# A change to a kernel

A Trainium2 kernel in raw Bass. Each change is traced through the code before it is run; then its result is given, and at the end why.

## The inputs

From the reference program:

~~~python
kernel_name = 'mk_conv_attn_hybrid_d4_conv_nchw128_r4_6cc230'
~~~

The reference program's inputs, by name, type and shape:

~~~text
x: float32 [32, 32, 16, 16]
L0_conv_g: float32 [32]
L0_conv_w_qkv: float32 [384, 32]
L0_conv_mem_kv: float32 [2, 4, 32, 4]
L0_conv_w_out: float32 [32, 128]
L0_conv_b_out: float32 [32]
L1_conv_weight_comp: float32 [32, 169]
L1_conv_kpe: float32 [1, 1, 51, 51]
L2_attn_v_matrix: float32 [4, 8, 1, 32, 32]
L2_attn_q_matrix: float32 [4, 8, 1, 32, 32]
L2_ffn_router_w: float32 [32, 8]
L2_ffn_router_b: float32 [8]
L2_ffn_expert_w: float32 [8, 32, 32]
L2_ffn_expert_b: float32 [8, 32]
L3_attn_Wq: float32 [32, 32]
L3_attn_bq: float32 [32]
L3_attn_Wk: float32 [32, 32]
L3_attn_bk: float32 [32]
L3_attn_Wv: float32 [32, 32]
L3_attn_bv: float32 [32]
L3_attn_Wu: float32 [32, 64]
L3_attn_bu: float32 [64]
L3_attn_pos_w: float32 [1023]
L3_attn_ln_gamma: float32 [64]
L3_attn_ln_beta: float32 [64]
L3_attn_Wf: float32 [64, 32]
L3_attn_bf: float32 [32]
L3_ffn_ffn_w1: float32 [33, 19, 32, 128]
L3_ffn_ffn_b1: float32 [33, 19, 128]
L3_ffn_ffn_w2: float32 [33, 19, 128, 32]
L3_ffn_ffn_b2: float32 [33, 19, 32]
L3_ffn_wq: float32 [33, 19, 32, 32]
L3_ffn_wk: float32 [33, 19, 32, 32]
L3_ffn_wv: float32 [33, 19, 32, 32]
L3_ffn_wo: float32 [33, 19, 32, 32]
L3_ffn_attn_mask: bool [33, 19]
L3_ffn_ffn_mask: bool [33, 19]
~~~

## The kernel

This version passes the check below. Parts that the changes do not touch are left out, as marked.

~~~python
import concourse.bass as bass
import numpy as np
from concourse import mybir
from contextlib import ExitStack
F32 = mybir.dt.float32
BF16 = mybir.dt.bfloat16
I32 = mybir.dt.int32
ALU = mybir.AluOpType
ACT = mybir.ActivationFunctionType
AXX = mybir.AxisListType.X
B, C, H, W = 32, 32, 16, 16
N = H * W
J, G = 4, 8
S = N // 128
COLS = G * N
CH = 512
NCH = COLS // CH
# ... lines 18 to 27 left out
E = 8
AH, AHD = 4, 8
NB, NOPS, HID = 33, 19, 128
EARLY = 128 + 2 * 23 * W + 384 + C + MEM + 128 + MEM + 2 + CONV_P ** 2
LASTING = 3 * 128 + AH * 32 + 32 + E + J + E + 2 * C + 9 + 7 * 128 + J * E + NOPS + NB + 1 + AH
TOP, SPAN = 64, 8192
EPS_GN, EPS_T, EPS_A = 1e-5, 1e-5, 1e-3
# ... lines 35 to 38 left out
        mm = pe.matmul(m.ps[32 * q:32 * q + 32, bank, 0:NQ], m.gather[:, g, :],
                       sq[:, g * N + q * NQ:g * N + (q + 1) * NQ], start=first, stop=final)
    return mm
SPREAD_SETS = ((0, 0, G // 2), (4, G // 2, G))
BANKS_FREE = NCH // 2
# ... lines 44 to 47 left out
    for bank, g0, g1 in SPREAD_SETS:
# ... lines 49 to 54 left out
def spread_chunk(m, k):
    bank, g0, g1 = SPREAD_SETS[k // BANKS_FREE]
# ... lines 57 to 60 left out
def keep_busy(pe, m, bank, n, what=None):
    t = m.lasting if what is None else what
    for _ in range(n):
        pe.matmul(m.ps[:, bank, :], t[:, 0:128], t[:, 0:CH], start=True, stop=True)
def token_norm(m, sem, name, parts, outs, eps, mean_w, gamma=None, ready=None):
# ... lines 66 to 75 left out
    ps = m.ps
# ... lines 77 to 86 left out
        for half in range(2):
# ... lines 88 to 94 left out
        for half in range(2):
# ... lines 96 to 101 left out
    def run_dve(dve, first=None):
        for k in range(NCH):
# ... lines 104 to 106 left out
            for i in range(n):
                dve.tensor_tensor(ch(outs[i], k), ch(parts[i], k), ps[:, MEAN_BANK[k], :], ALU.subtract).then_inc(centred, 1)
        for half in range(2):
            dve.wait_ge(std_ready, half + 1)
            dve.reciprocal(m.rstd[:, half * NQ:(half + 1) * NQ],
# ... lines 112 to 140 left out
    norm = Mem()
    norm.pe, norm.dve, norm.act, norm.done = run_pe, run_dve, run_act, scaled
    norm.shifted = shifted
    return norm
def linear_attention(nc, m, sem, d):
    ps = m.ps
# ... lines 147 to 198 left out
    def rows_of(j):
        return slice(32 * j, 32 * j + 32)
    def tokens(u):
        return slice(u * 128, (u + 1) * 128)
# ... lines 203 to 211 left out
    with nc.Block() as block:
        @block.tensor
        def _(pe):
# ... lines 215 to 302 left out
            pe.transpose(ps[:, 4, 0:64].bitcast(BF16), m.kparts[:, :, :].rearrange("p j r -> p (j r)"),
                         m.identb[:, :]).then_inc(turned, 1)
# ... lines 305 to 343 left out
        def _(dve):
            own = sem("la_dve")
            for g in range(G):
                c = slice(g * N, (g + 1) * N)
                dve.tensor_scalar(m.z[:, c], m.x[:, c], m.bag[:, 2 * g:2 * g + 1], m.inv8[:, g:g + 1],
                                  ALU.subtract, ALU.mult).then_inc(z_made, 1)
            dve.wait_ge(z_made, G)
            for g in range(BY_ACT, G):
                c = slice(g * N, (g + 1) * N)
                dve.tensor_tensor(m.tmpB[:, c], m.z[:, c], m.z[:, c], ALU.mult).then_inc(squared_v, 1)
            dve.wait_ge(m.early_loaded, 16)
            dve.tensor_reduce(m.small[:, 0:1], m.memk[:, :], AXX, ALU.max).then_inc(own, 1)
# ... lines 356 to 362 left out
            dve.reciprocal(m.rstd[:, 0:NQ], m.rstd[:, NQ:2 * NQ]).then_inc(inv_ready, 1)
            dve.wait_ge(m.lasting_loaded, 16 * 2)
            dve.tensor_tensor(m.wobd[:, :].rearrange("p (h c) -> p h c", h=HEADS),
                              m.wo[:, None, :].broadcast_to([128, HEADS, C]),
                              m.blkone[:, 0:128:C].unsqueeze(2).broadcast_to([128, HEADS, C]),
                              ALU.mult).then_inc(wo_spread, 1)
            dve.wait_ge(z_made, G)
            for k in range(NCH):
                c = slice(k * CH, (k + 1) * CH)
                dve.wait_ge(spread, k // BANKS_FREE + 1)
                dve.tensor_tensor(by_quarter(xn[:, c]), by_quarter(m.z[:, c]), spread_chunk(m, k),
                                  ALU.mult).then_inc(xn_ready, 1)
            for w in range(UN):
# ... lines 376 to 378 left out
                dve.tensor_reduce(m.kmax[:, b:b + 2], ps[:, j, :].rearrange("p (a n) -> p a n", a=2),
                                  AXX, ALU.max).then_inc(kmax_ready, 1)
# ... lines 381 to 387 left out
            def subtract_maxima(u):
                dve.tensor_reduce(by_head(q_stat(m.qmax, u)), q_bank(u), AXX, ALU.max).then_inc(qmax_ready, 1)
                dve.wait_ge(qmax_ready, u + 1)
                dve.tensor_tensor(q_unit(u), q_bank(u),
                                  by_head(q_stat(m.qmax, u)).unsqueeze(3).broadcast_to([128, J, HEADS, DH]),
                                  ALU.subtract).then_inc(qsub_done, 1)
            def invert_sums(u):
                dve.wait_ge(qexp_done, u + 1)
                dve.tensor_reduce(by_head(q_stat(m.qsum, u)), q_unit(u), AXX, ALU.add).then_inc(qsum_ready, 1)
                dve.wait_ge(qsum_ready, u + 1)
                dve.reciprocal(q_stat(m.qinv, u), q_stat(m.qsum, u)).then_inc(qinv_ready, 1)
            def sum_context(n):
                bank, b0, b1 = W2_BANKS[n]
                dve.wait_ge(w2_ready, n + 1)
                dve.tensor_tensor(m.w2sum[:, b0:b1, :], ps[:, bank, 0:(b1 - b0) * 33].rearrange("p (b c) -> p b c", c=33),
                                  m.kmem[:, b0:b1, :], ALU.add).then_inc(w2_summed, 1)
# ... lines 404 to 425 left out
            dve.reciprocal(m.ksum[:, :].unsqueeze(2), m.w2sum[:, :, C:C + 1]).then_inc(kinv_ready, 1)
# ... lines 427 to 429 left out
            dve.tensor_tensor(m.w2[:, :, :], m.w2sum[:, :, 0:C],
                              m.ksum[:, :, None].broadcast_to([128, B, C]), ALU.mult).then_inc(w2_scaled, 1)
            for k in range(NCH):
                c = slice(k * CH, (k + 1) * CH)
                dve.wait_ge(out_ready, k + 1)
                dve.scalar_tensor_tensor(m.x[:, c], ps[:, k, :], m.bout[:, 0:1], m.x[:, c],
                                         ALU.add, ALU.add).then_inc(added, 1)
        @block.scalar
        def _(act):
            for g in range(BY_ACT):
                c = slice(g * N, (g + 1) * N)
# ... lines 441 to 445 left out
            act.activation(m.kem[:, :], m.memk[:, :], ACT.Exp, bias=m.small[:, 1:2]).then_inc(memexp_done, 1)
# ... lines 447 to 451 left out
            def key_exponentials(r, a):
                act.activation(ek[:, RND * r:RND * (r + 1), 2 * a:2 * a + 2, :].rearrange("p u j d -> p j u d"),
                               ps[:, 4 + 2 * a:6 + 2 * a, :].rearrange("p j (u d) -> p j u d", u=RND),
                               ACT.Exp).then_inc(kexp_done, 1)
            def query_exponentials(u):
                act.wait_ge(qsub_done, u + 1)
                act.activation(qt[:, u, :, :], qt[:, u, :, :], ACT.Exp).then_inc(qexp_done, 1)
# ... lines 459 to 468 left out
            act.activation(m.kfac[:, :], m.kmax[:, :], ACT.Exp, bias=m.small[:, 0:1], scale=-1.0).then_inc(f_done, 1)
# ... lines 470 to 512 left out
        def _(pool):
            built = sem("la_pool")
            pool.wait_ge(m.lasting_loaded, 16 * 2)
            pool.tensor_copy(m.identb[:, :], m.ident[:, :]).then_inc(built, 1)
# ... lines 517 to 523 left out
            for q, (lo, hi) in enumerate(CLASS_SPANS):
                n = hi - lo + 1
                pool.tensor_copy(m.wclass[:, :, R - hi:R - lo + 1],
                                 wc[:, CLASS0:CLASS0 + CLASSES, CLASS0 + q:CLASS0 + q + 1]
                                 .broadcast_to([C, CLASSES, n])).then_inc(classes, 1)
# ... lines 529 to 535 left out
            pool.tensor_tensor(left, km, part[0], ALU.subtract).then_inc(parts, 1)
# ... lines 537 to 539 left out
            pool.tensor_tensor(part[2], left, part[1], ALU.subtract).then_inc(parts, 1)
            pool.wait_ge(f_done, 1)
            pool.wait_ge(w2mem_copied, 1)
            for half in range(2):
                g = slice(half * G // 2, (half + 1) * G // 2)
                pool.tensor_tensor(m.kmem[:, half * B // 2:(half + 1) * B // 2, :].rearrange("p (g j) c -> p g j c", j=J),
                                   m.kfac[:, :].rearrange("p (j g) -> p g j", j=J)[:, g, :].unsqueeze(3)
                                   .broadcast_to([128, G // 2, J, 33]),
                                   m.w2mem[:, None, None, :].broadcast_to([128, G // 2, J, 33]),
                                   ALU.mult).then_inc(memterm, 1)
            for u in range(UN):
                pool.wait_ge(qinv_ready, u + 1)
                pool.tensor_tensor(q_unit(u), q_unit(u), by_head(q_stat(m.qinv, u)).unsqueeze(3)
                                   .broadcast_to([128, J, HEADS, DH]), ALU.mult).then_inc(qnorm_done, 1)
def peripheral_convolution(nc, m, sem, d):
    ps = m.ps
# ... lines 556 to 571 left out
    HR = H // S
    NT = H + HR
    norm = second_norm(m, sem, d)
# ... lines 575 to 589 left out
    with nc.Block() as block:
        @block.sync
        def _(sp):
            norm.sp(sp)
# ... lines 594 to 611 left out
        def _(pe):
# ... lines 613 to 615 left out
            keep_busy(pe, m, 7, 5)
            for q in range(NCH):
                pe.wait_ge(norm.done, 2 * (q + 1))
# ... lines 619 to 622 left out
            pe.wait_ge(norm.cast, 6)
            pe.wait_ge(norm.left, 4)
# ... lines 625 to 634 left out
            for n in range(NT - 4, NT):
# ... lines 636 to 639 left out
            for ci in range(C // 4):
                if ci == 1:
                    pe.wait_ge(turned_copied, 2)
                for step, half in (("own", 0), ("shared", 0), ("shared", 1), ("own", 1)):
                    for cc in range(4):
# ... lines 645 to 651 left out
                        else:
                            cols = slice(half * HR * W, (half + 1) * HR * W)
# ... lines 654 to 656 left out
            keep_busy(pe, m, 4, 11)
        @block.scalar
        def _(act):
            norm.act(act)
# ... lines 661 to 679 left out
        def _(pool):
            norm.pool(pool)
# ... lines 682 to 684 left out
        def _(dve):
            norm.dve(dve)
# ... lines 687 to 689 left out
            for w in made_by[1]:
# ... lines 691 to 693 left out
                dve.tensor_tensor(T[:, t, :].rearrange("p (c x) -> p c x", c=C),
                                  ps[:, w % 4, :].rearrange("p (c x) -> p c x", c=C),
                                  m.kmat[:, half, None, y * W:(y + 1) * W].broadcast_to([128, C, W]),
                                  ALU.add).then_inc(t_copied_v, 1)
# ... lines 698 to 701 left out
            for k in range(NCH):
                c = slice(k * CH, (k + 1) * CH)
                dve.tensor_tensor(m.x[:, c], m.x[:, c], m.tmpB[:, c], ALU.add).then_inc(added, 1)
def linear_transformer(nc, m, sem):
    ps = m.ps
# ... lines 707 to 737 left out
    def spread(dve, dst, src):
        return dve.tensor_tensor(dst.rearrange("p g (j c) -> p g j c", j=J),
                                 src.unsqueeze(2).broadcast_to([128, GH, J, 32]),
                                 m.blkone[:, :].rearrange("p (j c) -> p j c", j=J).unsqueeze(1)
                                 .broadcast_to([128, GH, J, 32]), ALU.mult)
    norm = token_norm(m, sem, "ln1", [m.x], [m.z], EPS_T, m.blkmean)
    with nc.Block() as block:
        @block.tensor
        def _(pe):
            norm.pe(pe)
            for q in range(NCH):
                pe.wait_ge(norm.done, max(q + 1, BANKS_FREE))
# ... lines 750 to 785 left out
                        mm.then_inc(r_ready[hf], 1)
                    for g in range(GH):
                        mm = pe.matmul(bank_mw(hf)[:, g * 32:(g + 1) * 32], half(abd, hf)[:, g, :],
                                       half(m.wt, hf)[:, g, :], start=True, stop=True)
                    mm.then_inc(wt_ready[hf], 1)
                if L < LAYERS - 1:
                    for hf in HALVES:
                        pe.wait_ge(r_copied[hf], L + 1)
                        for g in range(GH):
                            mm = pe.matmul(bank_rg(hf)[:, g * 32:(g + 1) * 32], half(abd, hf)[:, g, :],
                                           half(m.rmat, hf)[:, g, :], start=True, stop=True)
                        mm.then_inc(g_ready[hf], 1)
            for hf in HALVES:
                pe.wait_ge(wbd_made[hf], 1)
                for g in range(GH):
                    mm = pe.transpose(ps[:, hf, g * 128:(g + 1) * 128], half(abd, hf)[:, g, :], m.ident[:, :])
                mm.then_inc(w_ready[hf], 1)
            for k in range(NCH):
                pe.wait_ge(w_copied[k // 2], 1)
                for h in range(2):
                    g = 2 * k + h
                    mm = pe.matmul(ps[:, (2, 3, 4, 6)[k], h * N:(h + 1) * N], gbd[:, g, :], m.z[:, g * N:(g + 1) * N],
                                   start=True, stop=True)
                mm.then_inc(out_ready, 1)
        @block.gpsimd
        def _(pool):
            for spent in m.spent[1]:
                pool.sem_clear(spent)
        @block.vector
        def _(dve):
            norm.dve(dve)
            for hf in HALVES:
                dve.wait_ge(g_ready[hf], 1)
                dve.tensor_tensor(half(gbd, hf), by_batch(ps[:, 5 + 2 * hf, :]),
                                  m.blkone[:, None, :].broadcast_to([128, GH, 128]), ALU.mult).then_inc(g_masked[hf], 1)
            for L in range(LAYERS):
                for hf in HALVES:
                    dve.wait_ge(m_ready[hf], L + 1)
                    if L > 0:
                        dve.wait_ge(g_ready[hf], L + 1)
                    dve.scalar_tensor_tensor(half(m.amat, hf), by_batch(bank_mw(hf)), 1.0 / (N * ZHEADS),
                                             m.ident32[:, None, :].broadcast_to([128, GH, 32]),
                                             ALU.mult, ALU.add).then_inc(a_made[hf], 1)
                    dve.wait_ge(a_made[hf], L + 1)
                    spread(dve, half(abd, hf), half(m.amat, hf)).then_inc(abd_made[hf], 1)
                if L < LAYERS - 1:
                    for hf in HALVES:
                        dve.wait_ge(g_ready[hf], L + 2)
                        spread(dve, half(gbd, hf), by_batch(bank_rg(hf))).then_inc(g_masked[hf], 1)
            for hf in HALVES:
                dve.wait_ge(wt_copied[hf], LAYERS)
                spread(dve, half(abd, hf), half(m.wt, hf)).then_inc(wbd_made[hf], 1)
            for hf in HALVES:
                dve.wait_ge(w_ready[hf], 1)
                dve.tensor_copy(half(gbd, hf).rearrange("p g d -> p (g d)"), ps[:, hf, :]).then_inc(w_copied[hf], 1)
            for k in range(NCH):
                c = slice(k * CH, (k + 1) * CH)
                dve.wait_ge(out_ready, k + 1)
                dve.tensor_tensor(m.x[:, c], m.x[:, c], ps[:, (2, 3, 4, 6)[k], :], ALU.add).then_inc(added, 1)
        @block.scalar
        def _(act):
            norm.act(act)
            for q in range(NCH):
                act.wait_ge(zt_ready, q + 1)
                act.activation(zt[:, q * CH:(q + 1) * CH], ps[:, q, :], ACT.Copy).then_inc(zt_copied, 1)
            for L in range(LAYERS):
                for q in range(NCH):
                    hf = q // (NCH // 2)
                    act.wait_ge(p_ready[hf], NCH // 2 * L + q % (NCH // 2) + 1)
                    act.activation(m.pmat[:, 2 * q:2 * q + 2, :].rearrange("p g d -> p (g d)"), ps[:, q, :],
                                   ACT.Copy).then_inc(p_copied[hf], 1)
                for hf in HALVES:
                    if L < LAYERS - 1:
                        act.wait_ge(r_ready[hf], L + 1)
                        act.activation(half(m.rmat, hf), by_batch(bank_rg(hf)), ACT.Copy).then_inc(r_copied[hf], 1)
                    act.wait_ge(wt_ready[hf], L + 1)
                    act.activation(half(m.wt, hf), by_batch(bank_mw(hf)), ACT.Copy).then_inc(wt_copied[hf], 1)
def mixture_of_experts(nc, m, sem):
    ps = m.ps
    z = m.z
# ... lines 866 to 871 stand in the diff
    gt_ready = sem("me_gt_ready")
    gt_copied = sem("me_gt_copied")
    gate_ready = sem("me_gate_ready")
    gated = sem("me_gated")
    out_ready = sem("me_out_ready")
    added = sem("me_added")
# ... lines 878 to 885 stand in the diff
        def _(pe):
# ... lines 887 to 918 stand in the diff
                        pe.matmul(ps[:, 6 + k % 2, :], m.ebbd[:, i, :], m.gt[:, k * CH:(k + 1) * CH],
                                  start=(i == 0), stop=False)
                pe.wait_ge(gated, J * (q + 1))
                for j in range(J):
                    mm = pe.matmul(ps[32 * j:32 * j + 32, 6 + k % 2, :], m.ew4[:, grp, :], m.gz[:, (J * q + j) % GZ, :],
                                   start=False, stop=(grp == 1))
                mm.then_inc(out_ready, 1)
        @block.sync
        def _(sp):
            sp.wait_ge(norm.done, NCH)
            for j in range(J):
                for e in range(4):
                    sp.dma_start(m.zrep[32 * e:32 * e + 32, j, :], z[32 * j:32 * j + 32, :]).then_inc(repeated, 16)
        def add(dve, k):
            c = slice(k * CH, (k + 1) * CH)
            dve.wait_ge(out_ready, 2 * (k + 1))
            dve.tensor_tensor(m.x[:, c], m.x[:, c], ps[:, 6 + k % 2, :], ALU.add).then_inc(added, 1)
        @block.vector
        def _(dve):
            norm.dve(dve)
            n = 0
            def step(ins):
                nonlocal n
# ... lines 942 to 979 stand in the diff
                dve.wait_ge(gate_ready, w + 1)
                if w >= GZ and w % J == 0:
                    dve.wait_ge(out_ready, (w - GZ) // J + 1)
                dve.tensor_tensor(m.gz[:, w % GZ, :], m.zrep[:, j, k * CH:(k + 1) * CH], ps[:, w % GATE_BANKS, :],
                                  ALU.mult).then_inc(gated, 1)
                if w % E == E - 1 and k >= 1:
                    add(dve, k - 1)
            add(dve, NCH - 1)
# ... lines 988 to 999 stand in the diff
            pool.memset(m.gparts[:, :, 3, :], 0.0).then_inc(parts_made, 1)
            for spent in m.spent[2]:
                pool.sem_clear(spent)
def squared_attention(nc, m, sem):
    ps = m.ps
    z = m.z
    vm = m.vm
    vtok = m.tmpA
    exact = [m.tmpB, m.rstd]
    q, k_ = exact
    projected = sem("sa_projected")
    silu_done = sem("sa_silu_done")
    q_masked = sem("sa_q_masked")
    v_ready = sem("sa_v_ready")
    v_biased = sem("sa_v_biased")
    v_done = sem("sa_v_done")
    v_zeroed = sem("sa_v_zeroed")
    v_spread = sem("sa_v_spread")
    scores_ready = sem("sa_scores_ready")
    causal_done = sem("sa_causal_done")
    below_squared = sem("sa_below_squared")
    diag_squared = [sem("sa_diag_squared_v"), sem("sa_diag_squared_p")]
    act_done = sem("sa_act_done")
    pv_ready = sem("sa_pv_ready")
    pv_copied = sem("sa_pv_copied")
    order = [(g, h, jp) for g in range(G) for h in range(AH) for jp in range(2)]
    NU = len(order)
    UG = NU // G
    SLOTS = 8
    LAG = 6
    def rows_of(j):
        return slice(32 * j, 32 * j + 32)
    def diagonal(u):
        return m.att[:, u % SLOTS, :, :].rearrange("p k (d n) -> p k d n", n=128)[:, :, 0::2, :]
    norm = token_norm(m, sem, "ln3", [m.x], [m.z], EPS_T, m.blkmean)
    with nc.Block() as block:
        @block.tensor
        def _(pe):
            norm.pe(pe)
            for x in range(2):
                for k in range(NCH):
                    if x == 0:
                        pe.wait_ge(norm.done, max(k + 1, BANKS_FREE))
                    pe.matmul(ps[:, NCH * x + k, :], m.wqkbd[:, x, :], z[:, k * CH:(k + 1) * CH],
                              start=True, stop=True).then_inc(projected, 1)
            for t in range(G * S):
                if t % 4 == 0:
                    pe.wait_ge(silu_done, NCH + t // 4 + 1)
                mm = pe.matmul(ps[:, NCH + t // 4, (t % 4) * 128:(t % 4) * 128 + 128], z[:, t * 128:(t + 1) * 128],
                               m.wvbd[:, :], start=True, stop=True)
                if t % 4 == 3:
                    mm.then_inc(v_ready, 1)
            def scores(u0):
                g, h, _ = order[u0]
                if u0 % (2 * UG) == 0:
                    pe.wait_ge(q_masked, AH * (g // 2 + 1))
                if u0 == 2:
                    pe.wait_ge(v_biased, 2)
                if u0 >= 2:
                    pe.wait_ge(causal_done, u0 - 1)
                    pe.wait_ge(below_squared, u0 - 1)
                for s in range(S):
                    at = g * N + s * 128
                    for u in (u0, u0 + 1):
                        for k in range(2):
                            rows = rows_of(2 * order[u][2] + k)
                            mm = pe.matmul(ps[:, 2 * (u % 3) + k, s * N:N + s * 128], k_[rows, at:at + 128],
                                           m.qm[rows, h, at:(g + 1) * N], start=True, stop=True)
                        if s == S - 1:
                            mm.then_inc(scores_ready, 1)
            def position(g):
                pe.wait_ge(v_done, g // 2 + 1)
                for s in range(S):
                    pe.matmul(ps[:, 6 + g % 2, N:2 * N], vtok[:, (2 * g + s) * 128:(2 * g + s + 1) * 128],
                              m.relt[:, s, :], start=(s == 0), stop=(s == S - 1))
            def values(u0):
                g, h, _ = order[u0]
                if u0 % UG == 0:
                    if g == 0:
                        pe.wait_ge(v_biased, NCH)
# ... lines 1080 to 1100 left out
        def _(dve):
            norm.dve(dve)
            def mask_queries(k, h):
                if h == 0:
                    dve.wait_ge(silu_done, k + 1)
                c = slice(k * CH, (k + 1) * CH)
# ... lines 1107 to 1114 left out
            for k in range(NCH):
                dve.wait_ge(v_ready, k + 1)
                dve.tensor_tensor(vtok[:, k * CH:(k + 1) * CH].rearrange("p (a d) -> p a d", d=32),
                                  ps[:, NCH + k, :].rearrange("p (a d) -> p a d", d=32),
                                  m.bv[:, None, :].broadcast_to([128, 16, 32]), ALU.add).then_inc(v_biased, 1)
            for u in range(NU):
# ... lines 1121 to 1123 left out
                dve.tensor_tensor(diagonal(u),
                                  ps[:, 2 * (u % 3):2 * (u % 3) + 2, :]
                                  .rearrange("p k (d n) -> p k d n", n=128)[:, :, 0:3:2, :],
                                  m.causal[:, None, None, :].broadcast_to([128, 2, 2, 128]),
# ... lines 1128 to 1136 left out
        def _(act):
            norm.act(act)
            for x in range(2):
                for k in range(NCH):
                    c = slice(k * CH, (k + 1) * CH)
# ... lines 1142 to 1144 left out
            def silu_values(k):
                c = slice(k * CH, (k + 1) * CH)
# ... lines 1147 to 1154 left out
            def spread_values(first, end):
                act.wait_ge(v_done, end)
                t = slice(4 * J * first, 4 * J * end)
                for h in range(AH):
                    c = slice(AHD * h, AHD * (h + 1))
# ... lines 1160 to 1182 left out
    norm = token_norm(m, sem, "sa_norm", [m.sa, m.pa], [m.sa, m.pa], EPS_A, m.blkmean64, gamma)
# ... lines 1184 to 1188 left out
    both = ((1, m.pa), (0, m.sa))
    last_norm = token_norm(m, sem, "ln4", [m.x], [m.h], EPS_T, m.blkmean,
                           ready=lambda eng, k: eng.wait_ge(summed, NCH + k + 1))
    def run_pe(pe):
        norm.pe(pe)
        for w, (i, _) in enumerate(both):
            pe.wait_ge(norm.done, 2 * BANKS_FREE if w == 0 else 2 * NCH)
# ... lines 1196 to 1205 left out
    def run_dve(dve, first):
        norm.dve(dve)
        for w, (i, part) in enumerate(both):
            for k in range(NCH):
                c = slice(k * CH, (k + 1) * CH)
                dve.wait_ge(norm.shifted, 2 * k + i + 1)
                dve.wait_ge(u_ready, NCH * w + k + 1)
                dve.scalar_tensor_tensor(part[:, c], ps[:, 4 * w + k, :], m.bu[:, i:i + 1], part[:, c],
                                         ALU.add, ALU.mult).then_inc(gated, 1)
        for k in range(NCH):
            c = slice(k * CH, (k + 1) * CH)
            dve.tensor_tensor(m.x[:, c], m.x[:, c], z[:, c], ALU.add).then_inc(summed, 1)
        for k in range(NCH):
            c = slice(k * CH, (k + 1) * CH)
            dve.wait_ge(relu_done, k + 1)
            dve.wait_ge(summed, k + 1)
            dve.tensor_tensor(m.x[:, c], m.x[:, c], m.tmpB[:, c], ALU.add).then_inc(summed, 1)
        last_norm.dve(dve, first)
    def run_act(act):
        norm.act(act)
# ... lines 1226 to 1231 left out
    gate.pe, gate.dve, gate.act, gate.done = run_pe, run_dve, run_act, last_norm.done
    m.gate = gate
def next_codes(dve, m, made, prod, n=0):
# ... lines 1235 to 1237 left out
    dve.tensor_reduce(m.nextcode[:, :], prod.rearrange("a s o -> a o s"), AXX, ALU.max).then_inc(made, 1)
    dve.wait_ge(made, n + 2)
    dve.scalar_tensor_tensor(m.nextcode[:, :], m.revop[:, :], float(SPAN), m.nextcode[:, :],
                             ALU.mult, ALU.add).then_inc(made, 1)
    dve.wait_ge(made, n + 3)
    return n + 3
def routed_blocks(nc, m, sem):
    ps = m.ps
# ... lines 1246 to 1257 left out
    NAMES = ("loaded", "up_loaded", "matrices", "mats_ready", "mats_masked", "u_ready", "u_copied", "vt_ready",
             "vt_copied", "s_ready", "max_done", "parts", "m_ready", "m_copied", "st_ready", "exp_done", "pv_ready",
# ... lines 1260 to 1265 left out
    for p in range(2):
        sets.append({name: sem(f"rb{p}_{name}") for name in NAMES})
    def rows_of(j):
        return slice(32 * j, 32 * j + 32)
# ... lines 1270 to 1288 left out
    def up_pair(r):
        return slice(2 * (r % 3), 2 * (r % 3) + 2)
# ... lines 1291 to 1299 left out
    with nc.Block() as block:
        @block.sync
        def _(sp):
            regs = registers(sp, "sp")
            sp.dma_start(m.atab[:, :], m.d_atab).then_inc(tables, 16)
            def body(p):
# ... lines 1306 to 1310 left out
                with sp.If(sp.snap(regs[2]) > 1):
                    sp.dma_start(m.wsm[p].rearrange("d k (j c) -> d k j c", j=J),
                                 row(m.d_small)[0].rearrange("d (k c) -> d k c", k=4)[:, :, None, :]
                                 .broadcast_to([C, 4, J, C])).then_inc(sg["matrices"], 16)
                with sp.Else():
                    sp.nop()
                sp.dma_start(m.w1[p], row(m.d_w1).broadcast_to([J, C, HID])).then_inc(sg["up_loaded"], 16)
                sp.dma_start(m.b1[:, p:p + 1], row(m.d_b1)[0]).then_inc(sg["loaded"], 16)
                sp.dma_start(m.w2f[p], row(m.d_w2)[0]).then_inc(sg["loaded"], 16)
                sp.dma_start(m.b2[:, p:p + 1], row(m.d_b2).broadcast_to([J, C, 1])).then_inc(sg["loaded"], 16)
# ... lines 1321 to 1329 left out
        def _(pe):
            regs = registers(pe, "pe")
            def body(p, leading=False):
                sg, old = sets[p], sets[1 - p]
                def scores(g, j, half):
                    cols = slice(g * N, (g + 1) * N)
# ... lines 1336 to 1338 left out
                def shift(g, j):
                    return pe.matmul(ps[:, 4 + j % 2, :].rearrange("p (t n) -> p t n", t=S), m.sel[rows_of(j), g, :],
                                     m.mrow[rows_of(j), g % 2, None, :].broadcast_to([32, S, N]),
# ... lines 1342 to 1351 left out
                def maxima(g):
                    pe.wait_ge(sg["parts"], 4 * (g + 1))
                    for s in range(S):
                        mm = pe.transpose(m_ps[:, s * 128:(s + 1) * 128],
                                          m.parts[:, g % 2, s, :, :].rearrange("p j r -> p (j r)"), m.identb[:, :])
                    mm.then_inc(sg["m_ready"], 1)
                def pair_turned(g, i):
# ... lines 1359 to 1361 left out
                    if 2 * g + i > 0:
                        pe.wait_ge(sg["exp_done"], 2 * g + i)
# ... lines 1364 to 1377 left out
                def values(g):
                    pe.wait_ge(sg["exp_done"], 2 * (g + 1))
# ... lines 1380 to 1417 left out
                    pe.sem_inc(old["through"], 1)
# ... lines 1419 to 1489 left out
                    pe.sem_inc(old["through"], 1)
# ... lines 1491 to 1519 left out
            pe.wait_ge(gate.done, BANKS_FREE)
            keep_busy(pe, m, 0, 3)
            pe.wait_ge(gate.done, NCH)
# ... lines 1523 to 1527 left out
        def _(act):
            regs = registers(act, "act")
            def body(p):
                sg = sets[p]
                def attention():
# ... lines 1533 to 1545 left out
                    for g in range(G):
                        for i in range(2):
# ... lines 1548 to 1550 left out
                            act.activation(m.et[:, g % 2, 2 * i:2 * i + 2, :], ps[:, 4:6, :], ACT.Exp).then_inc(sg["exp_done"], 1)
# ... lines 1552 to 1589 left out
                act.sem_inc(sg["through"], 1)
            gate.act(act)
            act.activation(m.warm[:, :], m.eps[0:1, 0:1], ACT.Exp)
            act.sem_inc(sets[1]["through"], 1)
# ... lines 1594 to 1597 left out
        def _(pool):
# ... lines 1599 to 1601 left out
            def body(p):
                sg, old = sets[p], sets[1 - p]
                def split(g):
# ... lines 1605 to 1611 left out
                    pool.tensor_tensor(m.left[:, :, :], mx, part[0], ALU.subtract).then_inc(sg["parts"], 1)
# ... lines 1613 to 1615 left out
                    pool.tensor_tensor(part[2], m.left[:, :, :], part[1], ALU.subtract).then_inc(sg["parts"], 1)
# ... lines 1617 to 1639 left out
        def _(dve):
            regs = registers(dve, "dve")
            def choose(p, again=True, row=None, read=None):
                n = 0
                def step(ins):
                    nonlocal n
                    ins.then_inc(ctl, 1)
                    n += 1
                    dve.wait_ge(ctl, n)
# ... lines 1649 to 1652 left out
                step(dve.tensor_reduce(sc[:, 0:1], r, AXX, ALU.max))
                step(dve.scalar_tensor_tensor(m.ckey[:, :], r, sc[:, 0:1], m.nextcode[:, :], ALU.is_ge, ALU.mult))
                if read is not None:
                    dve.sem_inc(read, 1)
                step(dve.tensor_reduce(sc[:, 1:2], m.ckey[:, :], AXX, ALU.max))
                step(dve.tensor_scalar(m.packed[:, :], sc[:, 1:2], -1.0, float((TOP + 1) * SPAN - 1),
                                       ALU.mult, ALU.add))
# ... lines 1660 to 1662 left out
                st = m.state[:, 4 * p:4 * p + 3]
                dve.tensor_scalar(st[:, 1:2], m.packed[:, :], 2, 31, ALU.logical_shift_right,
                                  ALU.bitwise_and).then_inc(ctl, 1)
                dve.tensor_scalar(st[:, 2:3], m.packed[:, :], 3, None, ALU.bitwise_and).then_inc(ctl, 1)
                step(dve.tensor_scalar(st[:, 0:1], m.packed[:, :], 7, 63, ALU.logical_shift_right, ALU.bitwise_and))
# ... lines 1668 to 1670 left out
                dve.tensor_scalar(m.lim[:, :], st[:, 0:1], -128.0, float(SPAN - 1 - 128), ALU.mult,
                                  ALU.add).then_inc(ctl, 1)
# ... lines 1673 to 1677 left out
            def body(p):
                sg = sets[p]
                def attention():
# ... lines 1681 to 1685 left out
                    def maximum(g, h_):
                        a = pair(h_)[0]
                        dve.wait_ge(sg["s_ready"], scored(g, h_))
                        dve.tensor_reduce(m.mx[:, g, 2 * a:2 * a + 4], ps[:, a:a + 2, :].rearrange("p i (s m) -> p (i s) m", s=S),
                                          AXX, ALU.max).then_inc(sg["max_done"], 1)
# ... lines 1691 to 1693 left out
                    def invert(g):
                        dve.wait_ge(sg["y_kept"], g + 1)
                        dve.reciprocal(m.yz[:, g, N:2 * N], m.yz[:, g, N:2 * N]).then_inc(sg["inv_done"], 1)
# ... lines 1697 to 1710 left out
                def feed_forward():
# ... lines 1712 to 1714 left out
                    def relu(r):
# ... lines 1716 to 1718 left out
                        dve.tensor_scalar(hidden_pair(r), ps[:, up_pair(r), :], m.b1[:, p:p + 1], 0.0, ALU.add,
# ... lines 1720 to 1733 left out
                dve.sem_inc(sg["through"], 1)
            def first_choice():
                dve.wait_ge(gate.done, 1)
                choose(0, again=False)
            gate.dve(dve, first_choice)
            dve.sem_inc(sets[1]["through"], 1)
            state(dve, "dve", regs, 0)
            in_turns(dve, regs, body)
            dve.wait_ge(gate.done, NCH)
            dve.wait_ge(finished, 1)
            for k in range(NCH):
                c = slice(k * CH, (k + 1) * CH)
                dve.tensor_tensor(m.x[:, c], m.x[:, c], h[:, c], ALU.add).then_inc(added, 1)
def place(nc, m, ctx):
    def sb(name, shape, dt=F32):
        return ctx.enter_context(nc.sbuf_tensor(name, shape, dt))
    m.ps = ctx.enter_context(nc.psum_tensor("ps", [128, 8, CH], F32))
# ... lines 1751 to 1803 left out
    m.ew4 = view(at, "", [E // 4, C])
    m.zrep = view(r, "", [J, COLS])
    m.sele = view(3 * r + 4608 + COLS, "", [E, 128], BF16)
    at = 0
    nl = G * S * J * E
    m.lg = view(at, "", [nl]); at += nl
    m.elg = view(at, "", [nl]); at += nl
    m.key = view(at, "", [nl]); at += nl
    m.one1 = view(at, "", [nl]); at += nl
    m.sel2 = view(at, "", [nl]); at += nl
    m.gparts = view(at, "", [G * S, 4, 32], BF16); at += G * S * 64
    m.stat = view(at, "", [4, G * S * J]); at += 4 * G * S * J
    m.gt = view(at, "", [COLS], BF16); at += COLS // 2
# ... lines 1817 to 1826 left out
    m.sel = view(3 * r, "", [G, 128], BF16)
# ... lines 1828 to 1844 left out
    (m.ident, m.blkone, m.causal, m.headmask, m.ident32, m.rank, m.jmask, m.rb, m.ebrep, m.bv, m.gam,
     m.bet, m.bu, m.bf, m.bqk, m.wqkbd, m.wvbd, m.rwbd, m.wubd, m.wfbd, revop, revstep, m.hcol) = packed(
        m.lasting, [[128], [128], [128], [AH, 32], [32], [E], [J], [E], [C], [C], [2], [2], [2], [1], [2],
                    [2, 128], [128], [J * E], [2, 128], [2, 128], [NOPS], [NB + 1], [AH]])
# ... lines 1849 to 1851 left out
    m.identb = sb("identb", [128, 128], BF16)
    m.blkmean = sb("blkmean", [128, 128])
    m.blkmean64 = sb("blkmean64", [128, 128])
    m.sele32 = view(3 * r + 7168, "", [E, 128])
# ... lines 1856 to 1905 left out
def load_first(nc, m, sem, d):
# ... lines 1907 to 1914 left out
    with nc.Block() as block:
        @block.tensor
        def _(pe):
            pe.wait_ge(cleared, 1)
            keep_busy(pe, m, 7, 8, m.tmpA)
# ... lines 1920 to 1944 left out
        def _(dve):
# ... lines 1946 to 1953 left out
            dve.reciprocal(m.inv8[:, :], m.std8[:, :]).then_inc(inv, 1)
# ... lines 1955 to 1958 left out
def second_norm(m, sem, d):
# ... lines 1960 to 1963 left out
    done = sem("gn1_done")
# ... lines 1965 to 1972 left out
    def run_dve(dve):
# ... lines 1974 to 1979 left out
        dve.reciprocal(m.inv8[:, :], m.std8[:, :]).then_inc(inv, 1)
        dve.wait_ge(inv, 1)
        dve.wait_ge(moments, G)
        for g in range(G):
            c = slice(g * N, (g + 1) * N)
            dve.tensor_scalar(m.z[:, c], m.x[:, c], m.bag[:, 2 * g:2 * g + 1], m.inv8[:, g:g + 1],
                              ALU.subtract, ALU.mult).then_inc(done, 1)
# ... lines 1987 to 1997 left out
    def run_pool(pool):
        pool.wait_ge(m.loaded_classes, 16 * 16)
        for s in range(2):
            pool.wait_ge(cast, s + 3)
            pool.tensor_tensor(rest[s], rest[s], m.bparts[s][:, 0, :], ALU.subtract).then_inc(left, 1)
        for s in range(2):
            pool.wait_ge(cast, s + 5)
            pool.tensor_tensor(m.bparts[s][:, 2, :], rest[s], m.bparts[s][:, 1, :], ALU.subtract).then_inc(left, 1)
    norm = Mem()
    norm.sp, norm.dve, norm.act, norm.pool = run_sp, run_dve, run_act, run_pool
    norm.done, norm.cast, norm.left = done, cast, left
    return norm
def prepare(dve, m, made):
    n = 0
    def step(ins):
        nonlocal n
        ins.then_inc(made, 1)
        n += 1
        dve.wait_ge(made, n)
# ... lines 2017 to 2019 left out
    for i in range(3):
        step(dve.tensor_copy(m.ebpart[:, i, :], m.ebrep[:, :]))
        step(dve.tensor_tensor(m.ebrep[:, :], m.ebrep[:, :], m.ebpart[:, i, :], ALU.subtract))
        step(dve.tensor_tensor(m.ebbd[:, i, :].rearrange("p (j c) -> p j c", j=J),
                               m.ebpart[:, i, None, :].broadcast_to([128, J, C]),
                               m.jmask[:, :, None].broadcast_to([128, J, C]), ALU.mult))
    step(dve.tensor_copy(m.sele[:, :, :], m.sele32[:, :, :]))
    step(dve.tensor_copy(m.wt[:, :, :], m.ident32[:, None, :].broadcast_to([128, G, 32])))
# ... lines 2028 to 2032 left out
    step(dve.scalar_tensor_tensor(cd, m.maskf[:, :], 3.0, cd, ALU.mult, ALU.add))
    step(dve.scalar_tensor_tensor(cd, m.maskaf[:, :], -2.0, cd, ALU.mult, ALU.add))
    bc = [1, NB + 1, NOPS]
    base = m.base[:, :, :]
    step(dve.tensor_scalar(m.ro[:, :], m.revop[:, :], 4.0, float(SPAN - 1 - TOP * 4 - TOP * 128), ALU.mult, ALU.add))
    step(dve.tensor_scalar(m.rs[:, :], m.revstep[:, :], 128.0, None, ALU.mult))
    step(dve.tensor_tensor(base, m.rs[:, :].unsqueeze(2).broadcast_to(bc), m.ro[:, None, :].broadcast_to(bc), ALU.add))
    step(dve.tensor_tensor(base, base, m.codes[:, :, :], ALU.subtract))
    step(dve.scalar_tensor_tensor(m.codes[:, :, :], m.codes[:, :, :], 0.5, base, ALU.is_gt, ALU.mult))
    next_codes(dve, m, made, base, n)
def conv_attn_hybrid(nc, d):
    m = Mem()
    with ExitStack() as ctx:
        place(nc, m, ctx)
# ... lines 2047 to 2060 left out
            def sem(name):
                sems.append(stack.enter_context(nc.semaphore(name)))
                return sems[-1]
            return sem
        early = ctx.enter_context(ExitStack())
        sem = held(early)
# ... lines 2067 to 2071 left out
        sem = held(middle)
# ... lines 2073 to 2076 left out
        sem = held(late)
        linear_transformer(nc, m, sem)
        m.spent.append(list(sems))
        sem = held(ctx)
# ... lines 2081 to 2086 left out
def constants():
# ... lines 2088 to 2090 left out
    out = {"ident": np.eye(128, dtype=f),
# ... lines 2092 to 2095 left out
           "rank": np.broadcast_to(np.arange(E, 0, -1), (128, E)).astype(f),
# ... lines 2097 to 2099 left out
    part, j, e = p // 32, p // E % J, p % E
# ... lines 2101 to 2109 left out
    out["headmask"] = np.broadcast_to(np.arange(32)[None, :] // AHD == np.arange(AH)[:, None],
                                      (128, AH, 32)).astype(f)
    r = p % 32
    sel = (r[:, None] // 3 == np.arange(G))[:, :, None] & np.ones(128, bool)
    sel = np.where(sel, np.uint16(0xBF80), np.uint16(0)).reshape(128, -1).view(f)
    out["atab"] = sel
# ... lines 2116 to 2123 left out
def kernel(**inputs):
# ... lines 2125 to 2148 left out
    lasting = [c["ident"], c["blkone"], c["causal"], c["headmask"].reshape(128, -1), c["ident32"], c["rank"],
               c["jmask"], rows(a["L2_ffn_router_b"]), np.tile(eb, (128 // E, 1)), rows(a["L3_attn_bv"]),
# ... lines 2151 to 2158 left out
    arrays = {
# ... lines 2160 to 2168 left out
        "ew4": ew.reshape(E // 4, 4 * C, C).transpose(1, 0, 2),
# ... lines 2170 to 2186 left out
~~~

## The check

Each version is built for the chip and then run in the instruction-level simulator with its race detector on. The run must end, and the outputs must be finite and agree with the reference within bounds. A version can fail by a data race, a semaphore race, a deadlock, NaN or inf, wrong values, a read of memory that it has not written, or a refusal by the build. The simulator fills memory that was never written with NaN and refuses most reads of bytes that still belong to an earlier tile. The race detector takes semaphore waits and drains, with what follows from them, as order. Queue order serves between TensorE's matmuls and transposes, except in the row-tile case below; on another engine it does not order a compute instruction's write after an earlier compute instruction's read, whatever the distance. It also counts as data races, when nothing orders them, two engines on one PSUM bank and 32-partition quadrant, reads included; two matmuls from different row tiles of one tiling mode into one bank and quadrant; and two Pool instructions in which different Q7 cores both read or both write the same 16 partitions, the cores being counted from each operand's start partition. A wait on an engine's compute instruction covers its earlier compute instructions. Most reads of SBUF or PSUM bytes last written under another tensor's name are refused, padding included.

## Change 1, to the kernel above

~~~diff
--- before.py
+++ after.py
@@ -866,6 +866,7 @@
     NT = G * S * J
     logits_ready = sem("me_logits_ready")
     steps = sem("me_steps")
+    differences = sem("me_differences")
     exp_done = sem("me_exp_done")
     parts_made = sem("me_parts_made")
     repeated = sem("me_repeated")
@@ -878,8 +879,11 @@
     GATE_BANKS, GZ = 6, 8
     steps_of = [(k, grp, j) for k in range(NCH) for grp in range(E // 4) for j in range(J)]
     NW = len(steps_of)
-    def lots(t):
-        return t.rearrange("p (t e) -> p t e", e=E)
+    HT = NT // 2
+    def lots(t, half):
+        return t.rearrange("p (t e) -> p t e", e=E)[:, half * HT:(half + 1) * HT]
+    def turned_gates(half):
+        return ps[:, (1, 7)[half], :].bitcast(BF16)
     norm = token_norm(m, sem, "ln2", [m.x], [m.z], EPS_T, m.blkmean)
     with nc.Block() as block:
         @block.tensor
@@ -887,32 +891,39 @@
             norm.pe(pe)
             for t in range(G * S):
                 if t % 4 == 0:
-                    pe.wait_ge(norm.done, max(t // 4 + 1, BANKS_FREE))
-                mm = pe.matmul(ps[:, 0, t * 32:(t + 1) * 32], z[:, t * 128:(t + 1) * 128], m.rwbd[:, :],
+                    pe.wait_ge(norm.done, BANKS_FREE if t < 8 else NCH)
+                half = t // (G * S // 2)
+                mm = pe.matmul(ps[:, (0, 5)[half], t % 8 * 32:t % 8 * 32 + 32], z[:, t * 128:(t + 1) * 128], m.rwbd[:, :],
                                start=True, stop=True)
-            mm.then_inc(logits_ready, 1)
-            keep_busy(pe, m, 7, 14)
-            pe.wait_ge(parts_made, 4)
-            gt_ps = ps[:, 1:3, :].rearrange("p a n -> p (a n)").bitcast(BF16)
-            for t in range(G * S):
-                mm = pe.transpose(gt_ps[:, t * 128:(t + 1) * 128], m.gparts[:, t, :, :].rearrange("p a e -> p (a e)"),
-                                  m.identb[:, :])
                 if t % 8 == 7:
-                    mm.then_inc(gt_ready, 1)
-            pe.wait_ge(gt_copied, 2)
+                    mm.then_inc(logits_ready, 1)
+            def turn_gates(half):
+                pe.wait_ge(parts_made, 3 * half + 4)
+                for t in range(8 * half, 8 * half + 8):
+                    mm = pe.transpose(turned_gates(half)[:, t % 8 * 128:(t % 8 + 1) * 128],
+                                      m.gparts[:, t, :, :].rearrange("p a e -> p (a e)"), m.identb[:, :])
+                mm.then_inc(gt_ready, 1)
             def gate(w):
                 k, grp, j = steps_of[w]
                 if w >= GATE_BANKS:
                     pe.wait_ge(gated, w - GATE_BANKS + 1)
+                if w % J == 0 and grp == 0:
+                    pe.wait_ge(gt_copied, k // 2 + 1)
                 pe.matmul(ps[:, w % GATE_BANKS, :], m.sele[:, 2 * j + grp, :],
                           m.gt[:, k * CH:(k + 1) * CH], start=True, stop=True).then_inc(gate_ready, 1)
+            keep_busy(pe, m, 6, 5)
+            turn_gates(0)
             for w in range(J):
                 gate(w)
+            keep_busy(pe, m, 6, 6)
+            turn_gates(1)
             for q in range(NW // J):
                 for w in range(J * (q + 1), min(J * (q + 2), NW)):
                     gate(w)
                 k, grp, _ = steps_of[J * q]
                 if grp == 0:
+                    if k == 1:
+                        pe.wait_ge(gt_copied, 2)
                     if k >= 2:
                         pe.wait_ge(added, k - 1)
                     for i in range(3):
@@ -942,38 +953,46 @@
                 ins.then_inc(steps, 1)
                 n += 1
                 dve.wait_ge(steps, n)
-            l, k, one, sel = (lots(t) for t in (m.lg, m.key, m.one1, m.sel2))
-            bc = [128, NT, E]
-            st = m.stat
-            dve.wait_ge(logits_ready, 1)
-            step(dve.tensor_tensor(l, lots(ps[:, 0, :]), m.rb[:, None, :].broadcast_to(bc), ALU.add))
-            step(dve.tensor_reduce(st[:, 0, :], l, AXX, ALU.max))
-            rank = m.rank[:, None, :].broadcast_to(bc)
-            step(dve.tensor_tensor(l, l, st[:, 0, :].unsqueeze(2).broadcast_to(bc), ALU.subtract))
-            step(dve.scalar_tensor_tensor(k, l, 0.0, rank, ALU.is_ge, ALU.mult))
-            step(dve.tensor_reduce(st[:, 1, :], k, AXX, ALU.max))
-            step(dve.tensor_tensor(one, k, st[:, 1, :].unsqueeze(2).broadcast_to(bc), ALU.is_equal))
-            step(dve.scalar_tensor_tensor(k, one, -3.0e38, l, ALU.mult, ALU.add))
-            step(dve.tensor_reduce(st[:, 3, :], k, AXX, ALU.max))
-            step(dve.tensor_tensor(k, k, st[:, 3, :].unsqueeze(2).broadcast_to(bc), ALU.is_ge))
-            step(dve.tensor_tensor(k, k, rank, ALU.mult))
-            step(dve.tensor_reduce(st[:, 1, :], k, AXX, ALU.max))
-            step(dve.tensor_tensor(sel, k, st[:, 1, :].unsqueeze(2).broadcast_to(bc), ALU.is_equal))
-            step(dve.tensor_tensor(sel, sel, one, ALU.add))
-            dve.wait_ge(exp_done, 1)
-            step(dve.tensor_tensor(sel, sel, lots(m.elg), ALU.mult))
-            step(dve.tensor_reduce(st[:, 1, :], sel, AXX, ALU.add))
-            step(dve.reciprocal(st[:, 2, :], st[:, 1, :]))
-            step(dve.tensor_tensor(sel, sel, st[:, 2, :].unsqueeze(2).broadcast_to(bc), ALU.mult))
-            g4 = m.sel2[:, :].rearrange("p (t e) -> p t e", t=G * S)
-            r4 = m.key[:, :].rearrange("p (t e) -> p t e", t=G * S)
-            dve.tensor_copy(m.gparts[:, :, 0, :], g4).then_inc(parts_made, 1)
-            dve.wait_ge(parts_made, 2)
-            step(dve.tensor_tensor(r4, g4, m.gparts[:, :, 0, :], ALU.subtract))
-            dve.tensor_copy(m.gparts[:, :, 1, :], r4).then_inc(parts_made, 1)
-            dve.wait_ge(parts_made, 3)
-            step(dve.tensor_tensor(r4, r4, m.gparts[:, :, 1, :], ALU.subtract))
-            dve.tensor_copy(m.gparts[:, :, 2, :], r4).then_inc(parts_made, 1)
+            bc = [128, HT, E]
+            def choose_experts(half):
+                l, k, one, sel = (lots(t, half) for t in (m.lg, m.key, m.one1, m.sel2))
+                most, place, share, second = (m.stat[:, i, half * HT:(half + 1) * HT] for i in range(4))
+                rank = m.rank[:, None, :].broadcast_to(bc)
+                def over(t):
+                    return t.unsqueeze(2).broadcast_to(bc)
+                dve.wait_ge(logits_ready, half + 1)
+                step(dve.tensor_tensor(l, ps[:, (0, 5)[half], 0:HT * E].rearrange("p (t e) -> p t e", e=E),
+                                       m.rb[:, None, :].broadcast_to(bc), ALU.add))
+                step(dve.tensor_reduce(most, l, AXX, ALU.max))
+                dve.tensor_tensor(l, l, over(most), ALU.subtract).then_inc(differences, 1)
+                dve.wait_ge(differences, half + 1)
+                step(dve.scalar_tensor_tensor(k, l, 0.0, rank, ALU.is_ge, ALU.mult))
+                step(dve.tensor_reduce(place, k, AXX, ALU.max))
+                step(dve.tensor_tensor(one, k, over(place), ALU.is_equal))
+                step(dve.scalar_tensor_tensor(k, one, -3.0e38, l, ALU.mult, ALU.add))
+                step(dve.tensor_reduce(second, k, AXX, ALU.max))
+                step(dve.tensor_tensor(k, k, over(second), ALU.is_ge))
+                step(dve.tensor_tensor(k, k, rank, ALU.mult))
+                step(dve.tensor_reduce(place, k, AXX, ALU.max))
+                step(dve.tensor_tensor(sel, k, over(place), ALU.is_equal))
+                step(dve.tensor_tensor(sel, sel, one, ALU.add))
+                dve.wait_ge(exp_done, half + 1)
+                step(dve.tensor_tensor(sel, sel, lots(m.elg, half), ALU.mult))
+                step(dve.tensor_reduce(place, sel, AXX, ALU.add))
+                step(dve.reciprocal(share, place))
+                step(dve.tensor_tensor(sel, sel, over(share), ALU.mult))
+                tiles = slice(8 * half, 8 * half + 8)
+                g4 = m.sel2[:, :].rearrange("p (t e) -> p t e", t=G * S)[:, tiles]
+                r4 = m.key[:, :].rearrange("p (t e) -> p t e", t=G * S)[:, tiles]
+                dve.tensor_copy(m.gparts[:, tiles, 0, :], g4).then_inc(parts_made, 1)
+                dve.wait_ge(parts_made, 3 * half + 2)
+                step(dve.tensor_tensor(r4, g4, m.gparts[:, tiles, 0, :], ALU.subtract))
+                dve.tensor_copy(m.gparts[:, tiles, 1, :], r4).then_inc(parts_made, 1)
+                dve.wait_ge(parts_made, 3 * half + 3)
+                step(dve.tensor_tensor(r4, r4, m.gparts[:, tiles, 1, :], ALU.subtract))
+                dve.tensor_copy(m.gparts[:, tiles, 2, :], r4).then_inc(parts_made, 1)
+            for half in range(2):
+                choose_experts(half)
             dve.wait_ge(repeated, 16 * J * 4)
             for w in range(NW):
                 k, grp, j = steps_of[w]
@@ -988,12 +1007,12 @@
         @block.scalar
         def _(act):
             norm.act(act)
-            act.wait_ge(steps, 3)
-            act.activation(m.elg[:, :], m.lg[:, :], ACT.Exp).then_inc(exp_done, 1)
-            gt_ps = ps[:, 1:3, :].rearrange("p a n -> p (a n)").bitcast(BF16)
-            for h in range(2):
-                act.wait_ge(gt_ready, h + 1)
-                act.activation(m.gt[:, h * 1024:(h + 1) * 1024], gt_ps[:, h * 1024:(h + 1) * 1024],
+            for half in range(2):
+                act.wait_ge(differences, half + 1)
+                act.activation(lots(m.elg, half), lots(m.lg, half), ACT.Exp).then_inc(exp_done, 1)
+            for half in range(2):
+                act.wait_ge(gt_ready, half + 1)
+                act.activation(m.gt[:, half * 1024:(half + 1) * 1024], turned_gates(half),
                                ACT.Copy).then_inc(gt_copied, 1)
         @block.gpsimd
         def _(pool):
~~~

### Trace

1. Hunks in order.
 - Adds semaphore `me_differences`.
 - `lots(t, half)` takes half of the lots, `HT = NT // 2`; `turned_gates(half)` names bank 1 or 7 as bf16.
 - PE: logits go to bank 0 or 5, with `logits_ready` once per eight tiles. Transposes are split, `gate` gains a `gt_copied` wait, `keep_busy` moves from bank 7 to bank 6, and k == 1 waits on `gt_copied` 2.
 - DVE: `choose_experts(half)` runs over halves of `lg`, `key`, `one1`, `sel2`, `elg`, `stat` and `gparts`. `parts_made` is counted 3 per half.
 - ACT: two exponentials gated by `differences`, two copies into `gt`.

2. Shapes. G=8, S=2, J=4, so NT=64, HT=32 and HT*E=256. Tile t writes `t % 8 * 32` to +32, so t=0 gives 0:32, t=7 gives 224:256 in bank 0, t=8 gives 0:32 in bank 5, and t=15 gives 224:256. DVE reads `ps[:, (0, 5)[half], 0:HT * E]`, exactly 256 columns. `m.rb` and `m.rank` are [E], broadcast to [128, 32, 8]. `stat[:, i, half * HT:...]` covers 0:32 and 32:64 of 64. `tiles` covers 0:8 and 8:16, and each tile has J*E = 32 values, so 256 values of `sel2` match the 32 lots. The shapes agree.

3. Are the z columns ready for the early logits? Tiles 0 to 7 read z columns 0:1024, chunks 0 and 1, after `norm.done` 2. Tiles 8 to 15 read 1024:2048 after 4. The norm's bank use is partly left out. Bank 0 was already taken at `norm.done` 2 by the earlier version. Bank 5 is now taken after 4, the count after which `linear_transformer`-style gates, and the projections `ps[:, NCH * x + k, :]` for x=1, write banks 4 to 7. That makes `norm.done` 4 a release of bank 5, and also of bank 6 for `keep_busy`, which comes after tile 15.

4. Does DVE now overwrite something the norm still uses? `logits_ready` 1 can arrive while the norm's second half is running, where it formerly implied `norm.done` 4. DVE issues `norm.dve(dve)` first, and `choose_experts` writes `m.lg`, `key`, `one1`, `sel2`, `stat` and `gparts`. The visible norm operands are `m.x`, `m.z`, `m.rstd` and the mean weights. The views start at `at = 0` of an arena also holding `ew4` and `zrep`. The norm's square buffer and the arena's base are in left-out lines, so this stays a residual doubt. No printed line puts a norm operand in that arena.

5. DVE chain, half 0. The add is a `step`, then the reduce is a `step`, then the subtraction increments `differences` to 1 and `dve.wait_ge(differences, 1)` follows before `k` reads `l`. Each later dependent pair has a `step` wait or a `parts_made` wait, which the Trainium skill asks for since the drain does not make a same-engine read-after-write safe. The old `steps` 3 wait on ACT is gone; `act.wait_ge(differences, half + 1)` replaces it, and only that subtraction increments the semaphore. ACT's read of `lg` half 0 and DVE's write of `lg` half 1 touch words 0:256 and 256:512, disjoint. `elg` is read after `exp_done` half+1. The add reads one PSUM input, which is legal.

6. `parts_made`. Pool's memset gives 1. Half 0: first copy gives 2, and the wait for 2 needs both. The second copy gives 3, the third gives 4. Half 1: 5, wait 5 (3+2); 6, wait 6; then 7. PE waits 4 and 7. Can 4 be met without the memset? DVE cannot pass its wait for 2 without it, so no. Nor can half 1's first copy stand in for the third, since DVE completes in its FIFO order. The third copy reads `key` half 0 unwaited, but half 1 writes only 256:512 of `key`. Memset and copies touch different `gparts` rows.

7. Transposes. `turned_gates(0)` is bank 1 with 1024 bf16 columns, and `t % 8 * 128` runs to 896:1024. Each output run is even and word-aligned, so pairs land properly. Input `gparts[:, t]` is 4*32=128 bf16 columns and `identb` is bf16, so the dtypes match. ACT copies 1024 columns into `gt[:, 0:1024]` or `gt[:, 1024:2048]`; reading bf16 from PSUM is allowed.

8. Banks against gates, GATE_BANKS=6.
 - w=0, bank 0: DVE's logits read is behind `parts_made` 4.
 - w=1, bank 1: ACT's read is behind w=0's `gt_copied` 1.
 - w=2 and 3: banks 2 and 3, free since `norm.done` 4.
 - w=5, bank 5: DVE read logits half 1 before `parts_made` 7, which `turn_gates(1)` waits for. Gates 0 to 3 are the only ones issued before that wait, so none touches bank 5 early.
 - w=6, bank 0: `gated` 1, as before.

9. q=0 writes bank 6 with k=0; after `norm.done` 4 only `keep_busy` used it and nothing reads that. Bank 7 first takes an output at q=2, k=1, after `pe.wait_ge(gt_copied, 2)`, which covers ACT's read of `turned_gates(1)`. Before that, `turn_gates(1)` writes bank 7 after `norm.done` 4. k=2 and k=3 then go through `added` 1 and 2.

10. Do gates read `gt` before it is written? w=0 to 7 read columns 0:512, w=8 to 15 read 512:1024; w=8 again checks `gt_copied` 1. w=16 (k=2, grp 0) waits `2 // 2 + 1` = 2 and reads 1024:1536. w=24, k=3, also needs 2. The `ebbd` matmuls at k=2 follow w=16's wait in queue order. ACT's write of half 1 meets PE reading half 0 only, so the bytes differ.

11. Deadlock. PE gives both `logits_ready` before any wait on DVE's `choose_experts`. ACT does exp 0, exp 1 (waits `differences` 2), then copy 0. DVE reaches `differences` 2 after half 0, needing only `exp_done` 1 and `logits_ready` 2. PE at w=0 waits for ACT's copy 0, and ACT waits for DVE, whose half 1 needs nothing from the gates. PE then waits `parts_made` 7, likewise free. DVE enters the gate loop with gates 0 to 3 ready. w=6 needs `gated` 1, which w=0 supplies. DVE w=8 needs `out_ready` 1, given at q=0 after `gated` 4. The chain ends.

12. Build matters. One more semaphore is live to the end; the total cannot be formed from the printed lines. `place` is shadowed only inside `choose_experts`. `n` stays with `step` through `nonlocal`. The loop later rebinds `k` in the outer function, which does not clash with the inner one.

13. Weighing: no printed line leads to a fault. The riskiest new access is `turned_gates(1)` in bank 7, shared with the k=1 output, closed by `pe.wait_ge(gt_copied, 2)`. Next is bank 5, reused by gate 5, closed by `pe.wait_ge(parts_made, 3 * half + 4)`. What remains is the early start of DVE beside the norm and the semaphore total. The forecast is a pass.

Verdict before the run: it passes the check (chance of passing: 85 in 100).

### Result

The version passed the check.

## Why change 1 passed

A near version failed with a data race:

~~~text
PsumBankConflict: PSUM bank conflict (core 0): PE WRITE(ps) and the earlier Activation READ(ps) both use PSUM bank 7, partitions 0-31, and nothing orders them: the earlier instruction is Activation instruction #150 and engine PE is only synchronized with Activation instructions through #149.
Prior Instruction I-2991 : ACT Activation wait:S[me_gt_ready]>=2 out=[dt.bfloat16@R_set+8704:[[65536, 128], [1, 1024]]] in=[dt.bfloat16@ps_set+7168:[[8192, 128], [1, 1024]], 0, 1, 0] func=ActivationFunctionType.Copy  update:S[me_gt_copied]++1
[cut]
~~~

From that version to this one:

~~~diff
--- before.py
+++ after.py
@@ -923,4 +923,6 @@
                 k, grp, _ = steps_of[J * q]
                 if grp == 0:
+                    if k == 1:
+                        pe.wait_ge(gt_copied, 2)
                     if k >= 2:
                         pe.wait_ge(added, k - 1)
~~~

The easiest place to break is bank 7, which now holds the second half of the turned gates: `turned_gates(1)` is `ps[:, (1, 7)[half], :]`. ACT copies it out and increments `gt_copied` to 2.

The outputs go to bank `6 + k % 2`, so the first output written to bank 7 is at q=2, k=1, grp 0. Before it, PE has issued gates up to w=15. Their `pe.wait_ge(gt_copied, k // 2 + 1)` asks only for 1 when k is 0 or 1. The wait for 2 first comes with gate w=16, issued at q=3. The `gated` waits do not help, since DVE does not wait for ACT's second copy.

In this version `if k == 1:` with `pe.wait_ge(gt_copied, 2)` orders the bank 7 matmuls after the copy. The near version lacks exactly these two lines. Its message names a PE write and ACT instruction I-2991, which reads `ps_set+7168` (bank 7), waits `me_gt_ready` >= 2 and updates `me_gt_copied`. It says that PE is synchronized only through ACT #149, the read being #150.

The deciding rule is in the check and the message: two engines on one PSUM bank and quadrant need an order. The Trainium skill's PSUM page says that the chip raises `PSUM_COLLISION` for a real overlap.

The trace in hindsight. The forecast rested on the right cause. Step 9 decided it, by placing the first bank 7 output at q=2 and closing it with `gt_copied` 2; step 13 named it the riskiest access. Recounting the banks, tiles, `parts_made` values and gate trips finds no false count. Step 11 is false in one word: DVE does not reach `differences` 2 "needing only" `exp_done` 1 and `logits_ready` 2, since half 0's `dve.wait_ge(parts_made, 2)` also needs Pool's memset. That memset is Pool's first instruction in the block and waits for nothing there, so the conclusion of no deadlock stands. Step 9 did not show that the gates' own waits reach only 1 before q=2, which is why the line is needed. Step 3's release of banks 5 and 6, step 4's view of the arena and step 12's semaphore total rested on left-out lines. The pass settles these doubts for the simulator and the build.

To carry over. When a staging buffer is split in halves and one half moves into a PSUM bank that a later accumulation uses, find the first write to that bank and check that a wait before it covers the half's last read, not only the first half's.
